# A change to a kernel

A Trainium2 kernel in raw Bass for eight cores. Each change is traced through the code before it is run; then its result is given, and at the end why.

## The inputs

From the reference program:

~~~python
kernel_name = 'mk_seq_preln_d1_jaxref_r8_b2f98b'
_drawn_inputs = setup_inputs
def setup_inputs(seed: int=0):
    np.random.seed(seed)
    _w = jnp.asarray
    def _L0_attn_setup():
        import jax, jax.numpy as jnp
        import numpy as np
        N_HEADS = 32
        ROPE_THETA = 10000.0
        def _rope_cos_sin(sl, head_dim, dtype):
            inv_freq = 1.0 / ROPE_THETA ** (jnp.arange(0, head_dim, 2, dtype=jnp.float32) / head_dim)
            pos = jnp.arange(sl, dtype=jnp.float32)
            freqs = pos[:, None] * inv_freq[None, :]
            emb = jnp.concatenate([freqs, freqs], axis=-1)
            return (jnp.cos(emb).astype(dtype), jnp.sin(emb).astype(dtype))
        def _rotate_half(x):
            h = x.shape[-1] // 2
            return jnp.concatenate([-x[..., h:], x[..., :h]], axis=-1)
        key = jax.random.key(seed)
        ks = jax.random.split(key, 5)
        bs, sl, hs = (2, 256, 512)
        scale = hs ** (-0.5)
        return {'hidden_states': jax.random.normal(ks[0], (bs, sl, hs), jnp.float32), 'wq': jax.random.normal(ks[1], (hs, hs), jnp.float32) * scale, 'wk': jax.random.normal(ks[2], (hs, hs), jnp.float32) * scale, 'wv': jax.random.normal(ks[3], (hs, hs), jnp.float32) * scale, 'wo': jax.random.normal(ks[4], (hs, hs), jnp.float32) * scale}
    _L0_attn_in = _L0_attn_setup()
    def _L0_ffn_setup():
        import jax, jax.numpy as jnp
        import numpy as np
        import math
        B, S, IN, OUT = (4, 256, 512, 512)
        E, R, K = (8, 64, 128)
        SCALE = 64.0 / 64.0
        MULTIPLIER = 1.0
        key = jax.random.key(seed)
        ks = jax.random.split(key, 6)
        return {'x': jax.random.normal(ks[0], (B, S, IN), jnp.float32), 'W_org': jax.random.normal(ks[1], (OUT, IN), jnp.float32) * 0.02, 'lora_down': jax.random.normal(ks[2], (E, IN, R), jnp.float32) * 0.02, 'lora_up': jax.random.normal(ks[3], (E, R, OUT), jnp.float32) * 0.02, 'lora_keys': jax.random.normal(ks[4], (E, K), jnp.float32), 'Wq': jax.random.normal(ks[5], (K, IN), jnp.float32) * 0.02}
    _L0_ffn_in = _L0_ffn_setup()
    _d = {'L0_attn_hidden_states': _L0_attn_in['hidden_states'], 'L0_attn_wq': _L0_attn_in['wq'], 'L0_attn_wk': _L0_attn_in['wk'], 'L0_attn_wv': _L0_attn_in['wv'], 'L0_attn_wo': _L0_attn_in['wo'], 'L0_ffn_W_org': _L0_ffn_in['W_org'], 'L0_ffn_lora_down': _L0_ffn_in['lora_down'], 'L0_ffn_lora_up': _L0_ffn_in['lora_up'], 'L0_ffn_lora_keys': _L0_ffn_in['lora_keys'], 'L0_ffn_Wq': _L0_ffn_in['Wq']}
    _x0 = _d['L0_attn_hidden_states']
    _d['L0_attn_hidden_states'] = jax.random.normal(jax.random.fold_in(jax.random.key(seed), 1), (2, 1024, 512), dtype=_x0.dtype)
    del _x0
    return _d
def setup_inputs(seed=0):
    import zlib
    import numpy as np
    out = dict(_drawn_inputs(seed))
    spreads = {}
    factors = {'L0_ffn_lora_keys': 23.6, 'L0_ffn_Wq': 27.221}
    for name, (base, spread) in spreads.items():
        noise = np.random.default_rng([zlib.crc32(name.encode()), seed]).standard_normal(out[name].shape)
        drawn = base * np.exp(spread * noise) if base else spread * noise
        out[name] = jnp.asarray(drawn.astype(out[name].dtype))
    for name, factor in factors.items():
        out[name] = (out[name] * factor).astype(out[name].dtype)
    return out
~~~

## The kernel

This version passes the check below. Parts that the changes do not touch are left out, as marked.

~~~python
from contextlib import ExitStack
import concourse.bass as bass
from concourse import mybir
ALU = mybir.AluOpType
ACT = mybir.ActivationFunctionType
AX = mybir.AxisListType
F32 = mybir.dt.float32
F32R = mybir.dt.float32r
BF16 = mybir.dt.bfloat16
P = 128
CORES = 8
HEADS = 32
THETA = 10000.0
EPS = 1e-5
EXPERTS, RANK, KEY = 8, 64, 128
EARLY_BLOCKS = {1: [(0, 0)], 2: [(0, 1)], 3: [(1, 0)], 4: [(1, 1)], 9: [(0, 2)], 10: [(1, 2)], 11: [(2, 0), (2, 1)]}
DMA = 16
def wait(eng, sem, value):
    if value > 0:
        eng.wait_ge(sem, value)
# ... lines 21 to 25 left out
        s.DC = dim // P
        s.CT = 512
        s.NC = seq // s.CT
        s.TT = s.CT // P
        s.KT = seq // P
        s.SG = HEADS // 16
        s.NU = 2 * s.SG
        s.GH = 4
        s.G = HEADS // s.GH
# ... lines 35 to 39 left out
MP = 2
RING = 3
def exact_product(pe, out, a_hi, a_lo, b_hi, b_lo, first, last, **how):
    pe.matmul(out, a_hi, b_hi, start=first, stop=False, **how)
    pe.matmul(out, a_hi, b_lo, start=False, stop=False, **how)
    return pe.matmul(out, a_lo, b_hi, start=False, stop=last, **how)
# ... lines 46 to 57 left out
class Stacks:
    def __init__(s, nc, z, sb, sem):
# ... lines 60 to 65 left out
        s.parts = {n: nc.dram_tensor(f"{n}_parts", [z.NC * z.G, 3, 2, z.HALF, z.GH, z.CT], BF16,
# ... lines 67 to 71 left out
    def load(s, sp, g, tc):
        z, par = s.z, g % RING
        own_q, own_k = (s.parts[n][g + tc * z.G].rearrange("s f e h t -> (s f e) (h t)") for n in "qk")
        row = 0
        for part, n in Q_RUNS:
# ... lines 77 to 79 left out
        row = 0
        for part, times in K_PARTS:
# ... lines 82 to 87 left out
class RowMax:
# ... lines 89 to 91 left out
        s.z, s.c, s.stacks = z, c, stacks
# ... lines 93 to 122 left out
        s.before = s.turn_at[0, z.NC - 1] + 1
# ... lines 124 to 132 left out
    def fill(s, pe, banks, lo, hi):
        z = s.z
        for k in range(lo, hi):
# ... lines 136 to 146 left out
            for j in range(heads):
                mm = pe.matmul(bank[:, j * width:(j + 1) * width], s.stacks.q[par][0:z.ROWS, qc, h0 + j, qt * P:(qt + 1) * P],
                               s.stacks.k[par][0:z.ROWS, kc, h0 + j, 0:width],
                               start=(j == 0), stop=(kc < qc), skip_group_check=True)
            if kc == qc:
                last_keys = bank[:, 0:heads * width].rearrange("p (h k) -> p h k", h=heads)[:, :, width - P:]
                after = s.c["causal"][:, :].rearrange("p (a k) -> p a k", a=1).broadcast_to([P, heads, P])
                mm = pe.matmul(last_keys, s.c["ident_b"][:, :], after, start=False, stop=True, skip_group_check=True)
            mm.then_inc(s.s_item, 1)
    def negate(s, dve, g, qc):
        base = MP * (s.z.NC * g + qc)
        m = s.top[:, g % 2, qc].rearrange("p h t -> p (h t)")
        part = [s.neg[:, qc, n].rearrange("p h t -> p (h t)") for n in range(MP)]
# ... lines 160 to 163 left out
    def take(s, dve, banks, lo, hi):
        z = s.z
        for k in range(lo, hi):
# ... lines 167 to 174 left out
            to = (s.top2[:, par] if kc < qc else s.top[:, par, qc])[:, h:h + heads, qt]
# ... lines 176 to 192 left out
class Values:
# ... lines 194 to 199 left out
    def copy(s, pool, g, chunk):
        z = s.z
        to = s.group[g % 2][:, chunk * z.TT:(chunk + 1) * z.TT, :, 0:z.HD]
        pool.tensor_copy(to.rearrange("p t h f -> p (t h) f"),
                         s.all[:, chunk, g].rearrange("p t (h f) -> p (t h) f", f=z.HD)).then_inc(s.s_group, 1)
    def residual(s):
        return s.all[:, :, :, :, :].rearrange("p c g t f -> p (c g t f)").rearrange("p (n d) -> p n d", n=s.z.KT)
class Finish:
    def __init__(s, nc, z, c, sb, sem):
        s.z, s.c = z, c
        s.LAST = z.G // 2 - 1
# ... lines 211 to 233 left out
        s.bounce = nc.dram_tensor("out_by_group", [z.G, z.GH, 2 * z.HD, z.S], F32, kind="Internal").ap()
        s.inverse = nc.dram_tensor("inverse_by_group", [z.G, z.GH, z.S], F32, kind="Internal").ap()
    def rows_out(s, sp, g):
        sp.wait_ge(s.s_raw, s.z.NC * (g + 1))
        sp.dma_start(s.bounce[g].rearrange("h r t -> (h r) t"),
                     s.raw[:, :, :].rearrange("p c t -> p (c t)")).then_inc(s.s_bounce, DMA)
    def sums_in(s, sp, g):
        z = s.z
        sp.wait_ge(s.s_bounce, DMA * (g + 1))
        wait(sp, s.s_back, DMA * g)
        sp.dma_start(s.sums[:, :], s.bounce[g][:, z.HD].rearrange("h (x y) -> h x y", x=P // z.GH)).then_inc(s.s_sums, DMA)
    def rows_in(s, sp, g):
        z, half = s.z, 64 * (g % 2)
        sp.wait_ge(s.s_bounce, DMA * (g + 1))
        wait(sp, s.s_div, g // 2)
        sp.dma_start(s.num[half:half + 64, :], s.bounce[g][:, 0:z.HD]).then_inc(s.s_num, DMA)
    def invert(s, dve, g):
        dve.wait_ge(s.s_sums, DMA * (g + 1))
        dve.reciprocal(s.sums[:, :], s.sums[:, :]).then_inc(s.s_inv, 1)
    def inverse_out(s, sp, g):
        sp.wait_ge(s.s_inv, g + 1)
        sp.dma_start(s.inverse[g].rearrange("h (x y) -> h x y", x=P // s.z.GH), s.sums[:, :]).then_inc(s.s_back, DMA)
    def inverse_in(s, sp, g):
        z, half = s.z, 64 * (g % 2)
        sp.wait_ge(s.s_back, DMA * (g + 1))
        one = s.inverse[g:g + 1].rearrange("a h t -> h a t").broadcast_to([z.GH, z.HD, z.S])
        sp.dma_start(s.inv[half:half + 64, :], one).then_inc(s.s_spread, DMA)
    def divide(s, eng, pair):
        eng.wait_ge(s.s_num, DMA * (2 * pair + 2))
        eng.wait_ge(s.s_spread, DMA * (2 * pair + 2))
        wait(eng, s.s_lo, pair)
        eng.tensor_tensor(s.attn[:, :], s.num[:, :], s.inv[:, :], ALU.mult).then_inc(s.s_div, 1)
    def upper(s, eng, copy, pair):
        eng.wait_ge(s.s_div, pair + 1)
        copy(s.hi[:, pair, :], s.attn[:, :]).then_inc(s.s_hi, 1)
    def lower(s, eng, pair):
        eng.wait_ge(s.s_hi, pair + 1)
        eng.tensor_tensor(s.lo[:, pair, :], s.attn[:, :], s.hi[:, pair, :].bitcast(F32), ALU.subtract).then_inc(s.s_lo, 1)
    def divide_first(s, dve):
        dve.wait_ge(s.s_num, DMA * (s.z.G - 1))
        dve.wait_ge(s.s_spread, DMA * (s.z.G - 1))
        dve.wait_ge(s.s_lo, s.LAST)
        dve.tensor_tensor(s.attn[0:64, :], s.num[0:64, :], s.inv[0:64, :], ALU.mult).then_inc(s.s_div, 1)
    def upper_first(s, dve):
        dve.wait_ge(s.s_div, s.LAST + 1)
        dve.tensor_copy(s.hi[0:64, s.LAST, :], s.attn[0:64, :]).then_inc(s.s_hi, 1)
    def lower_first(s, dve):
        dve.wait_ge(s.s_hi, s.LAST + 1)
        dve.tensor_tensor(s.lo[0:64, s.LAST, :], s.attn[0:64, :], s.hi[0:64, s.LAST, :].bitcast(F32),
                          ALU.subtract).then_inc(s.s_lo, 1)
    def turn_last(s, pe, chunk, bank):
        z = s.z
        pe.wait_ge(s.s_raw, z.NC * (z.G - 1) + chunk + 1)
        for t in range(z.TT):
            mm = pe.transpose(bank[:, t * P:(t + 1) * P], s.raw[:, chunk, t * P:(t + 1) * P], s.c["ident"][:, :])
        mm.then_inc(s.s_turned, 1)
    def divide_last(s, dve, chunk, bank):
# ... lines 291 to 295 left out
        wait(dve, s.s_rows, chunk)
        each = s.inv_last[:, :, :].rearrange("p t (h a) -> p (t h) a", a=1).broadcast_to([P, z.TT * z.GH, z.HD])
        dve.tensor_tensor(s.attn_last[:, :, :, :].rearrange("p t h f -> p (t h) f"),
                          rows[:, :, :, 0:z.HD].rearrange("p t h f -> p (t h) f"), each, ALU.mult).then_inc(s.s_last, 1)
    def turn_back(s, pe, chunk, bank):
        pe.wait_ge(s.s_last, chunk + 1)
        for t in range(s.z.TT):
            mm = pe.matmul(bank[64:, t * P:(t + 1) * P], s.attn_last[:, t].rearrange("p h f -> p (h f)"), s.c["ident"][:, :],
                           start=True, stop=True)
        mm.then_inc(s.s_rows, 1)
    def cols(s, chunk):
        return slice(chunk * s.z.CT, (chunk + 1) * s.z.CT)
    def upper_last(s, eng, copy, chunk, bank):
        eng.wait_ge(s.s_rows, chunk + 1)
        copy(s.hi[64:, s.LAST, s.cols(chunk)], bank[64:, :]).then_inc(s.s_hi, 1)
    def lower_last(s, dve, chunk, bank):
        cols = s.cols(chunk)
        dve.wait_ge(s.s_hi, s.LAST + chunk + 2)
        dve.tensor_tensor(s.lo[64:, s.LAST, cols], bank[64:, :], s.hi[64:, s.LAST, cols].bitcast(F32),
                          ALU.subtract).then_inc(s.s_lo, 1)
def project_tile(pe, z, c, finish, bank, n, blocks):
    cols = slice(n * P, (n + 1) * P)
    for k in blocks:
        pe.wait_ge(finish.s_lo, k + 1 + (n // z.TT + 1 if k == finish.LAST else 0))
        mm = exact_product(pe, bank, finish.hi[:, k, cols], finish.lo[:, k, cols], c["wo_hi"][:, k], c["wo_lo"][:, k],
                           k == 0, k == finish.LAST, skip_group_check=True)
    return mm
def layer_kernel(nc, z, x, w_in, rope, w_o, w_org, down_t, up, keys_t, wq, out):
    with ExitStack() as keep:
        def sb(name, shape, dt):
            return keep.enter_context(nc.sbuf_tensor(name, shape, dt))
        def sem(name):
            return keep.enter_context(nc.semaphore(name))
# ... lines 329 to 336 left out
        stacks = Stacks(nc, z, sb, sem)
        row_max = RowMax(nc, z, c, stacks, sb, sem)
        values = Values(z, sb, sem)
        project_phase(nc, z, c, x, w_in, rope, stacks, row_max, values)
# ... lines 341 to 343 left out
        for name in ("wo", "down"):
            for half in ("hi", "lo"):
                c[f"{name}_{half}"] = sb(f"{name}_{half}", [P, z.DC, z.D], F32R)
        finish = Finish(nc, z, c, sb, sem)
        stacks.third(sb)
        pairs = [keep.enter_context(nc.psum_tensor(f"bank_pair{n}", [P, 2, z.CT], F32)) for n in range(2)]
        singles = [keep.enter_context(nc.psum_tensor(f"bank{n}", [P, z.CT], F32)) for n in range(4, 8)]
        attention_phase(nc, z, c, x, (w_o, down_t, w_org, up, wq, keys_t), stacks, row_max, values, finish, pairs, singles)
        banks = [pair[:, n] for pair in pairs for n in range(2)] + [bank[:, :] for bank in singles]
        ffn_phase(nc, z, c, values, finish, banks, out)
def project_phase(nc, z, c, x, w_in, rope, stacks, row_max, values):
    NU = z.NU
    QKC = 2 * z.D
    with ExitStack() as ctx:
        def sb(name, shape, dt):
# ... lines 359 to 365 stand in the diff
        parts += [wraw[k][:, :].bitcast(BF16).rearrange("p (n e t) -> p n e t", n=3, e=2) for k in range(1, z.DC)]
        HOMES = len(parts)
        whi = sb("whi", [P, z.DC, 3 * z.D], F32R)
        wlo = sb("wlo", [P, z.DC, 3 * z.D], F32R)
        xhi = sb("xhi", [P, z.NC, z.DC, z.CT], F32R)
        xlo = sb("xlo", [P, z.NC, z.DC, z.CT], F32R)
        table = sb("table", [P, z.NC, 2, z.CT], F32)
        prod = sb("prod", [P, 2, 4, z.CT], F32)
        rot = sb("rot", [P, 2, 2, z.CT], F32)
        rest = wraw[0][:, 0:2 * z.CT].rearrange("p (e t) -> p e t", e=2)
        stats = sb("stats", [P, z.TT, 6], F32)
        mv = sb("mv", [P, z.TT, 2], F32)
        small = sb("small", [P, 4, z.TT], F32)
        pt = ctx.enter_context(nc.psum_tensor("pt", [P, 2, z.DC, P], F32))
        pu = ctx.enter_context(nc.psum_tensor("pu", [P, 2, 2, z.CT], F32))
        pv = ctx.enter_context(nc.psum_tensor("pv", [P, z.D], F32))
        spare = ctx.enter_context(nc.psum_tensor("spare_bank", [P, z.CT], F32))
        max_banks = [pt[:, n].rearrange("p k t -> p (k t)") for n in range(2)] + [spare[:, :]]
# ... lines 384 to 390 stand in the diff
        s_xn = sem("xn_ready")
        s_tr = sem("transposed")
        s_xhi = sem("xhi_ready")
        s_xlo = sem("xlo_ready")
        s_unit = sem("unit_projected")
        s_v = sem("v_projected")
        s_vout = sem("v_stored")
        s_prod = sem("products_ready")
        s_rot = sem("rotated")
        s_p1 = sem("part1_ready")
        s_rest = sem("rest_ready")
        s_p2 = sem("part2_ready")
        s_p3 = sem("part3_ready")
# ... lines 404 to 422 stand in the diff
                dst = to[g:g + z.GH, part, half].rearrange("g e h t -> g (e h) t")
                eng.dma_start(dst, parts[n % HOMES][:, part, half, :]).then_inc(s_put[n % HOMES], DMA)
# ... lines 425 to 465 stand in the diff
            eng.wait_ge(s_whi, n * z.DC + k + 1)
            eng.tensor_tensor(wlo[:, k, cols], wraw[k][:, cols], whi[:, k, cols].bitcast(F32), ALU.subtract).then_inc(s_wlo[n], 1)
        def part3(eng, n):
            eng.wait_ge(s_p2, n + 1)
            eng.tensor_tensor(parts[n % HOMES][:, 2], rest[:, :, :], parts[n % HOMES][:, 1], ALU.subtract).then_inc(s_p3, 1)
        def turned(i, t):
            return pu[:, 1, t - 2].rearrange("p (k t) -> p k t", k=z.DC) if i == 0 and t > 1 else pt[:, t % 2]
        def x_tile(buf, i, t):
            return buf[:, i, :, t * P:(t + 1) * P]
        @block.gpsimd
        def _(pool):
            pool.memset(c["ident"][:, :], 0.0).then_inc(s_setup, 1)
            pool.memset(c["ident_b"][:, :], 0.0).then_inc(s_setup, 1)
            pool.memset(c["causal"][:, :], 0.0).then_inc(s_setup, 1)
            pool.wait_ge(s_setup, 3)
            for m in (c["ident"], c["ident_b"]):
                pool.affine_select(out=m[:, :], in_=m[:, :], compare_op=ALU.not_equal, fill=1.0, base=0,
# ... lines 483 to 504 stand in the diff
                        pool.wait_ge(s_wlo[section], z.DC)
                wait(pool, s_p3, n)
                pool.wait_ge(s_p1, n + 1)
                pool.tensor_tensor(rest[:, :, :], rot[:, n % 2], parts[n % HOMES][:, 0], ALU.subtract).then_inc(s_rest, 1)
                if n >= POOL_PART3:
                    part3(pool, n)
            for n in range(2):
                for k in range(z.DC):
                    split_rest(pool, n, k)
            for n in range(2):
                pool.memset(values.group[n][:, :, :, z.HD:], 1.0).then_inc(values.s_ones, 1)
# ... lines 516 to 525 stand in the diff
                pool.wait_ge(s_vout, z.TT * (chunk + 1))
                values.copy(pool, 0, chunk)
        @block.scalar
        def _(act):
            def root(i):
                act.wait_ge(s_ln, LN_STEPS * i + 3)
                act.activation(small[:, 1], small[:, 0], ACT.Sqrt, scale=0.25).then_inc(s_sqrt, 1)
# ... lines 533 to 552 stand in the diff
            def whole_hi(n, blocks=range(z.DC)):
                act.wait_ge(s_wraw[n], DMA * z.DC)
                for k in blocks:
                    act.copy(whi[:, k, SECTIONS[n]], wraw[k][:, SECTIONS[n]]).then_inc(s_whi, 1)
            root(0)
            whole_hi(0, range(2))
            for t in range(z.TT):
                upper(0, t)
                if t < 2:
                    whole_hi(0, [t + 2])
# ... lines 563 to 580 stand in the diff
                    row_max.load_rows(act, 0, 0)
            row_max.load_rows(act, 0, 1)
        @block.vector
        def _(dve):
# ... lines 585 to 592 stand in the diff
                    ins = dve.bn_aggr(mv[:, t, :], stats[:, t, :])
                ins.then_inc(s_ln, 1)
                dve.wait_ge(s_ln, base + 2)
                dve.tensor_scalar(small[:, 0], mv[:, :, 1], EPS, None, ALU.add).then_inc(s_ln, 1)
            def ln_apply(i):
# ... lines 598 to 648 stand in the diff
            pe.wait_ge(c["s_const"], 3)
            def transpose(i, t):
                pe.wait_ge(s_xn, z.TT * i + t + 1)
                wait(pe, s_xlo, i * (z.TT + t - 1))
                for k in range(z.DC):
                    mm = pe.transpose(turned(i, t)[:, k, :], xn[:, t, k * P:(k + 1) * P], c["ident"][:, :])
                mm.then_inc(s_tr, 1)
            def first_half_unit(out, col):
                for k in range(z.DC):
                    pe.wait_ge(s_whi, k + 1)
                    pe.matmul(out, whi[:, k, col], xhi[:, 0, k], start=(k == 0), stop=False)
                for k in range(z.DC):
                    pe.wait_ge(s_wlo[0], k + 1)
                    pe.matmul(out, wlo[:, k, col], xhi[:, 0, k], start=False, stop=False)
                pe.wait_ge(s_xlo, z.TT)
# ... lines 664 to 691 stand in the diff
                    mm.then_inc(s_v, 1)
            def fill_maxima(lo, hi):
                for k in range(lo, hi):
                    if k == 0:
                        pe.wait_ge(s_xlo, z.KT)
                    row_max.fill(pe, max_banks, k, k + 1)
# ... lines 698 to 711 stand in the diff
            fill_maxima(MAX_CUTS[-1], row_max.before)
def attention_phase(nc, z, c, x, weights, stacks, row_max, values, finish, st, singles):
    STEPS = [(qc, kb) for qc in range(z.NC) for kb in range(z.TT * (qc + 1))]
    NS = len(STEPS)
    LAG = 2
    MASKED = [s for s, (qc, kb) in enumerate(STEPS) if kb >= z.TT * qc]
    WEIGHTS = ("wo", "down", "w_org", "up", "wq", "keys")
    def q0(step):
        qc, kb = STEPS[step]
        return max(0, kb - z.TT * qc) * P
    with ExitStack() as ctx:
        def sb(name, shape, dt):
            return ctx.enter_context(nc.sbuf_tensor(name, shape, dt))
        def sem(name):
            return ctx.enter_context(nc.semaphore(name))
        qs, ks = stacks.q, stacks.k
# ... lines 728 to 732 left out
        s_qk = stacks.s_qk
# ... lines 734 to 740 left out
        PAIRS_AHEAD = z.G // 2 - 2
        block = ctx.enter_context(nc.Block())
        def evacuate(eng, copy, g, qc):
            eng.wait_ge(s_pv, NS * g + (z.TT if qc == 0 else NS))
            wait(eng, finish.s_bounce, DMA * g)
            copy(finish.raw[:, qc, :], po[:, :]).then_inc(finish.s_raw, 1)
        @block.sync
        def _(sp):
            def load_stacks(g, tc):
                last_reader = NS - 1 if tc else NS - 1 - z.TT
                wait(sp, s_qk, 2 * (NS * (g - RING) + last_reader + 1))
                stacks.load(sp, g, tc)
            def load_residual():
                sp.wait_ge(values.s_group, z.NC * z.G)
                sp.dma_start(values.residual(), x.rearrange("(t p) d -> p t d", p=P)).then_inc(c["s_residual"], DMA)
            for g in range(z.G):
                if g == 0:
                    load_stacks(2, 0)
                if g + 2 < z.G:
                    load_stacks(g + 2, 1)
                if g == 0:
# ... lines 762 to 775 stand in the diff
            finish.rows_in(sp, z.G - 2)
            finish.inverse_in(sp, z.G - 2)
            load_residual()
        @block.gpsimd
        def _(pool):
            def mask(g, step):
                pool.wait_ge(s_exp, 2 * (NS * g + step) + 2)
                t = probs[step % RING][:, :, 0:P]
                pool.affine_select(out=t, in_=t, compare_op=ALU.is_ge, fill=0.0, base=0,
                                   pattern=[[0, z.GH], [1, P]], channel_multiplier=-1).then_inc(s_mask, 1)
            def split_rest(name, k):
                pool.wait_ge(s_hi, pieces.index((name, k)) + 1)
                pool.tensor_tensor(c[name + "_lo"][:, k], c[name][:, k], c[name + "_hi"][:, k].bitcast(F32),
                                   ALU.subtract).then_inc(s_lo, 1)
            pool.memset(stacks.k[2][z.ROWS:, :, :, :], 1.0).then_inc(stacks.s_ones, 1)
            pool.wait_ge(stacks.s_ones, 3)
            for g in range(z.G):
                pair = (g - 4) // 2
                for step in range(NS):
                    if step in MASKED:
                        mask(g, step)
                    if step == 3 and g + 1 < z.G:
                        wait(pool, s_pv, NS * g)
                        for chunk in range(z.NC):
                            values.copy(pool, g + 1, chunk)
                    if step == 4 and g % 2 == 0 and 0 <= pair < PAIRS_AHEAD:
                        finish.divide(pool, pair)
                    if step == 6 and g % 2 == 0 and 0 <= pair < PAIRS_AHEAD:
                        finish.lower(pool, pair)
                    if step == 4:
                        for name, k in SPLIT.get(g, ()):
                            split_rest(name, k)
        @block.scalar
        def _(act):
            def exps(g, step, pair):
                n = NS * g + step
                w = z.CT - q0(step)
                wait(act, s_pv, n - RING + 1)
# ... lines 814 to 816 left out
            for g in range(z.G):
                pair = (g - 4) // 2
                for step in range(NS):
                    if step == z.TT + LAG and g < z.G - 1:
                        evacuate(act, act.copy, g, 0)
                    exps(g, step, 0)
                    if step == LAG and 0 < g < z.G - 1:
                        evacuate(act, act.copy, g - 1, 1)
# ... lines 825 to 827 left out
                    if step == 5 and g % 2 == 0 and 0 <= pair < PAIRS_AHEAD:
                        finish.upper(act, act.copy, pair)
                    if step == 3 and g in SPLIT:
                        act.wait_ge(c["s_weights"], DMA * len(WEIGHTS))
                        for name, k in SPLIT[g]:
                            act.copy(c[name + "_hi"][:, k], c[name][:, k]).then_inc(s_hi, 1)
            evacuate(act, act.copy, z.G - 1, 1)
        @block.vector
        def _(dve):
            for g in range(z.G):
                for step in range(NS):
                    row_max.take(dve, max_banks, *row_max.slot(g, step))
                    if step == 8 and 0 < g < z.G - 1:
                        finish.invert(dve, g - 1)
            evacuate(dve, dve.tensor_copy, z.G - 2, 1)
            finish.divide(dve, PAIRS_AHEAD)
            finish.upper(dve, dve.tensor_copy, PAIRS_AHEAD)
            finish.lower(dve, PAIRS_AHEAD)
            finish.invert(dve, z.G - 2)
            evacuate(dve, dve.tensor_copy, z.G - 1, 0)
# ... lines 848 to 854 left out
        def _(pe):
            def scores(g, step, pair):
                n = NS * g + step
                qc, kb = STEPS[step]
                if kb == 0 and pair == 0:
                    pe.wait_ge(row_max.s_rows[qc], DMA * (g + 1))
                wait(pe, s_exp, 2 * n + pair - 1)
                for h in (2 * pair, 2 * pair + 1):
                    mm = pe.matmul(st[pair][:, h % 2, 0:z.CT - q0(step)],
                                   ks[g % RING][0:z.ROWS + MP, kb // z.TT, h, kb % z.TT * P:(kb % z.TT + 1) * P],
                                   qs[g % RING][0:z.ROWS + MP, qc, h, q0(step):], start=True, stop=True)
                mm.then_inc(s_qk, 1)
            def weigh(g, step):
# ... lines 868 to 872 left out
                if kb == 0:
                    wait(pe, finish.s_raw, z.NC * g + qc)
                    if qc == 0:
                        pe.wait_ge(values.s_group, z.NC * (g + 1))
                for h in range(z.GH):
                    mm = pe.matmul(po[32 * h:32 * h + 32, q0(step):], vg[g % 2][:, kb, h, :],
                                   probs[step % RING][:, h, 0:z.CT - q0(step)],
                                   start=(kb == 0), stop=(kb == z.TT * (qc + 1) - 1))
                mm.then_inc(s_pv, 1)
            def fill_up(step):
# ... lines 883 to 886 left out
                for n, k in EARLY_BLOCKS.get(step, ()):
                    if k == 0:
                        pe.wait_ge(row_max.s_taken, len(row_max.items))
                        if early[n] is turned:
                            pe.wait_ge(finish.s_lo, finish.LAST + 2)
                    project_tile(pe, z, c, finish, early[n][:, :], n, [k])
            pe.wait_ge(values.s_ones, 2)
            pe.wait_ge(stacks.s_ones, 2)
            for g in range(z.G):
# ... lines 896 to 913 left out
def ffn_phase(nc, z, c, values, finish, bank, out):
    ER = z.ER
    NT = z.KT
    BT = z.TT
# ... lines 918 to 920 left out
    with ExitStack() as ctx:
        def sb(name, shape, dt):
            return ctx.enter_context(nc.sbuf_tensor(name, shape, dt))
        def sem(name):
            return ctx.enter_context(nc.semaphore(name))
# ... lines 926 to 931 left out
        xn, ot, w_t = c["wo"], c["down"][:, 0:z.NC, :], c["down"][:, z.NC, :]
        stats = sb("stats2", [P, NT, 6], F32)
        mv = sb("mv2", [P, NT, 2], F32)
        small = sb("small2", [P, 4, NT], F32)
# ... lines 936 to 944 left out
        py = [bank[n] for n in (7, 5, 6, 4, 2, 3, 0, 1)]
# ... lines 946 to 957 left out
        s_xn = sem("xn2_ready")
        s_tr = sem("transposed2")
        s_xhi = sem("x2t_hi_ready")
        s_xlo = sem("x2t_lo_ready")
# ... lines 962 to 971 left out
        s_wlo = sem("w_ffn_lo_ready")
# ... lines 973 to 987 left out
        def _(sp):
# ... lines 989 to 993 left out
        def _(pool):
            pool.memset(ones[:, :], 1.0).then_inc(s_ones, 1)
        @block.scalar
        def _(act):
# ... lines 998 to 1003 left out
            def sum_tokens(n):
                for k in range(z.DC):
                    ins = act.activation(tile(xt_lo, n)[:, k], turns[n % BT][:, k], ACT.Copy, accum_out=tile_sums[:, k, n:n + 1])
# ... lines 1007 to 1031 left out
        def _(dve):
            def add(n):
# ... lines 1034 to 1036 left out
                ins = dve.bn_stats(stats[:, n, :], row_tile(n))
                if any(n == tiles[-1] for tiles in BATCHES):
                    ins.then_inc(s_ln, 1)
            def variance(b):
                dve.wait_ge(s_ln, LN_STEPS * b + 1)
                for n in BATCHES[b]:
                    ins = dve.bn_aggr(mv[:, n, :], stats[:, n, :])
# ... lines 1044 to 1052 left out
            def lower(n):
                dve.wait_ge(s_xhi, n + 1)
                if n < LATE:
                    dve.wait_ge(s_part, n + 1)
                dve.tensor_tensor(tile(xt_lo, n), turns[n % BT], tile(xt_hi, n).bitcast(F32),
                                  ALU.subtract).then_inc(s_xlo, 1)
# ... lines 1059 to 1111 left out
            for k in range(z.DC):
                cols = slice(k * P, (k + 1) * P)
# ... lines 1114 to 1120 left out
        def _(pe):
# ... lines 1122 to 1126 left out
            def transpose(n):
                pe.wait_ge(s_xn, n + 1)
                wait(pe, s_xlo, n - BT + 1)
                for k in range(z.DC):
                    mm = pe.transpose(turns[n % BT][:, k, :], xn[:, n % BT, k * P:(k + 1) * P], c["ident"][:, :])
                mm.then_inc(s_tr, 1)
# ... lines 1133 to 1144 left out
            for k in range(z.DC):
                mm = pe.matmul(pm[:, k * EXPERTS:(k + 1) * EXPERTS], c["wq"][:, 0, k * P:(k + 1) * P], c["keys"][:, 0, :],
# ... lines 1147 to 1155 left out
            for n in range(LATE, NT):
                pe.wait_ge(s_xn, n + 1)
                for k in range(z.DC):
                    mm = pe.matmul(psum[:, k:k + 1], xn[:, n % BT, k * P:(k + 1) * P], ones_column,
# ... lines 1160 to 1163 left out
            for k in range(z.DC):
                mm = pe.matmul(scores, total[:, k:k + 1], gate_w[:, k], start=(k == 0), stop=(k == z.DC - 1))
# ... lines 1166 to 1171 left out
            for r in range(ER):
                pe.wait_ge(s_ulo, r + 1)
                mm = exact_product(pe, pd, up_hi[:, r], up_lo[:, r], down[0][:, r], down[1][:, r], r == 0, r == ER - 1)
# ... lines 1175 to 1179 left out
            for chunk, cols in enumerate(HALVES):
                for k in range(z.DC):
                    if chunk == 0:
                        pe.wait_ge(s_wlo, k + 1)
                    mm = exact_product(pe, pout[chunk], wf_hi[:, k], wf_lo[:, k], xt_hi[:, k, cols], xt_lo[:, k, cols],
# ... lines 1185 to 1231 left out
~~~

## The check

Each version is built for the chip and then run in the instruction-level simulator with its race detector on. The run must end, and the outputs must be finite and agree with the reference within bounds. A version can fail by a data race, a semaphore race, a deadlock, NaN or inf, wrong values, a read of memory that it has not written, or a refusal by the build. The simulator fills memory that was never written with NaN and refuses most reads of bytes that still belong to an earlier tile.

## Change 1, to the kernel above

~~~diff
--- before.py
+++ after.py
@@ -359,7 +359,8 @@
             return ctx.enter_context(nc.sbuf_tensor(name, shape, dt))
         def sem(name):
             return ctx.enter_context(nc.semaphore(name))
-        xin = stacks.q[0][:, :, :, :].rearrange("p c h t -> p (c h t)").bitcast(F32).rearrange("p (t d) -> p t d", t=z.TT)
+        xin = [stacks.q[i][:, :, :, :].rearrange("p c h t -> p (c h t)").bitcast(F32).rearrange("p (t d) -> p t d", t=z.TT)
+               for i in range(z.NC)]
         xn = stacks.k[0][:, :, :, :].rearrange("p c h t -> p (c h t)").bitcast(F32).rearrange("p (t d) -> p t d", t=z.TT)
         wraw = [sb(f"w_in{k}", [P, 3 * z.D], F32) for k in range(z.DC)]
         parts = [sb(f"parts{n}", [P, 3, 2, z.CT], BF16) for n in range(2)]
@@ -384,7 +385,7 @@
         s_wraw = [sem(f"wraw_loaded{n}") for n in range(3)]
         s_whi = sem("whi_ready")
         s_wlo = [sem(f"wlo_ready{n}") for n in range(3)]
-        s_x = [sem(f"x_loaded{t}") for t in range(z.TT)]
+        s_x = [[sem(f"x_loaded{i}_{t}") for t in range(z.TT)] for i in range(z.NC)]
         s_table = [sem(f"table_loaded{i}") for i in range(z.NC)]
         s_ln = sem("ln_small")
         s_sqrt = sem("sqrt_ready")
@@ -404,19 +405,21 @@
         s_put = [sem(f"parts_stored{n}") for n in range(HOMES)]
         s_setup = sem("pool_setup")
         LN_STEPS = 3 + NEWTON_STEPS
-        POOL_PART3 = NU * z.NC - 2
         SECTIONS = [slice(n * z.D, (n + 1) * z.D) for n in range(3)]
-        ORDER = [(0, 1, 2, 3), (0, 2, 1, 3)]
-        SOON = NU + 1
+        UNITS = [(i, u) for first in range(z.SG) for i in range(z.NC) for u in range(first, NU, z.SG)]
+        LAST = len(UNITS) - 1
+        SOON = NU - 1
+        POOL_PART3 = LAST - 1
+        V_BLOCKS = {1: [1], 2: [2], 3: [3, 0]}
         CUTS = z.KT * z.DC
-        EARLY_CUTS = CUTS // 2
+        EARLY_CUTS = CUTS // 4
         MAX_CUTS = [(row_max.turn_at[0, 0] - 5) * max(0, n - EARLY_CUTS) // (CUTS - EARLY_CUTS) for n in range(CUTS + 1)]
         block = ctx.enter_context(nc.Block())
         v_banks = [pv[:, :]] + [pu[:, n // 2, n % 2, :] for n in range(4)]
         def v_bank(n):
             return v_banks[n % len(v_banks)]
-        def store_part(eng, i, p, part):
-            n, u = NU * i + p, ORDER[i][p]
+        def store_part(eng, n, part):
+            i, u = UNITS[n]
             to = stacks.parts["qk"[u // z.SG]]
             g = i * z.G + u % z.SG * z.GH
             for half in range(2):
@@ -425,41 +428,44 @@
         @block.sync
         def _(sp):
             def load_x(i):
-                wait(sp, s_xn, z.TT * i)
                 for t in range(z.TT):
                     row = i * z.CT + t * P
-                    sp.dma_start(xin[:, t, :], x[row:row + P, :]).then_inc(s_x[t], DMA)
-            def store_parts(i, p):
-                n = NU * i + p
+                    sp.dma_start(xin[i][:, t, :], x[row:row + P, :]).then_inc(s_x[i][t], DMA)
+            def load_w(n):
+                for k in range(z.DC):
+                    sp.dma_start(wraw[k][:, SECTIONS[n]], w_in[k * P:(k + 1) * P, SECTIONS[n]]).then_inc(s_wraw[n], DMA)
+            def load_table(i):
+                sp.dma_start(table[:, i], rope[i]).then_inc(s_table[i], DMA)
+            def store_parts(n):
                 sp.wait_ge(s_p2, n + 1)
-                store_part(sp, i, p, 1)
+                store_part(sp, n, 1)
                 sp.wait_ge(s_p3, n + 1)
-                store_part(sp, i, p, 2)
+                store_part(sp, n, 2)
             def load_first_stacks(g, tc):
                 sp.wait_ge(s_xn, z.KT)
                 sp.wait_ge(s_tr, z.KT)
-                first = [NU * tc + p for p in range(NU) if ORDER[tc][p] % z.SG == 0]
-                for n in first:
+                for n in range(NU // z.SG * tc, NU // z.SG * (tc + 1)):
                     sp.wait_ge(s_put[n % HOMES], 6 * DMA * (n // HOMES + 1))
                 stacks.load(sp, g, tc)
             load_x(0)
-            for n, cols in enumerate(SECTIONS):
-                for k in range(z.DC):
-                    sp.dma_start(wraw[k][:, cols], w_in[k * P:(k + 1) * P, cols]).then_inc(s_wraw[n], DMA)
-                if n < z.NC:
-                    sp.dma_start(table[:, n], rope[n]).then_inc(s_table[n], DMA)
+            load_w(0)
+            load_table(0)
+            load_w(1)
             load_x(1)
-            for p in range(NU):
-                store_parts(0, p)
-            store_parts(1, 0)
+            load_table(1)
+            load_w(2)
+            for n in range(NU - 1):
+                store_parts(n)
             load_first_stacks(0, 0)
-            store_parts(1, 1)
+            store_parts(NU - 1)
             load_first_stacks(0, 1)
+            store_parts(NU)
             load_first_stacks(1, 0)
-            store_parts(1, 2)
-            store_parts(1, 3)
+            store_parts(NU + 1)
             load_first_stacks(1, 1)
-            for n in range(NU * z.NC - HOMES, NU * z.NC):
+            for n in range(NU + 2, len(UNITS)):
+                store_parts(n)
+            for n in range(len(UNITS) - HOMES, len(UNITS)):
                 sp.wait_ge(s_put[n % HOMES], 6 * DMA * (n // HOMES + 1))
         def split_rest(eng, n, k):
             cols = SECTIONS[n]
@@ -483,22 +489,14 @@
                                    pattern=[[-1, P]], channel_multiplier=1).then_inc(c["s_const"], 1)
             pool.affine_select(out=c["causal"][:, :], in_=c["causal"][:, :], compare_op=ALU.is_ge, fill=-3e38,
                                base=0, pattern=[[-1, P]], channel_multiplier=1).then_inc(c["s_const"], 1)
-            def rotate(i):
-                for u in range(NU):
-                    n = NU * i + u
-                    pr, ro = prod[:, u % 2], rot[:, u % 2]
-                    wait(pool, s_p1, n - 1)
-                    wait(pool, s_rest, n - 1)
-                    pool.wait_ge(s_prod, 2 * n + 1)
-                    pool.tensor_tensor(ro[:, 0], pr[:, 0], pr[:, 1], ALU.subtract).then_inc(s_rot, 1)
-                    pool.wait_ge(s_prod, 2 * n + 2)
-                    pool.tensor_tensor(ro[:, 1], pr[:, 2], pr[:, 3], ALU.add).then_inc(s_rot, 1)
-                    if n and n - 1 != SOON:
-                        rest_of(n - 1)
-                    if n == SOON:
-                        rest_of(n)
-                if i == z.NC - 1:
-                    rest_of(NU * z.NC - 1)
+            def rotate(n):
+                pr, ro = prod[:, n % 2], rot[:, n % 2]
+                wait(pool, s_p1, n - 1)
+                wait(pool, s_rest, n - 1)
+                pool.wait_ge(s_prod, 2 * n + 1)
+                pool.tensor_tensor(ro[:, 0], pr[:, 0], pr[:, 1], ALU.subtract).then_inc(s_rot, 1)
+                pool.wait_ge(s_prod, 2 * n + 2)
+                pool.tensor_tensor(ro[:, 1], pr[:, 2], pr[:, 3], ALU.add).then_inc(s_rot, 1)
             def rest_of(n):
                 if n == 0:
                     for section in range(2):
@@ -516,10 +514,15 @@
             pool.wait_ge(values.s_ones, 2)
             pool.memset(stacks.k[1][z.ROWS:, :, :, :], 1.0).then_inc(stacks.s_ones, 1)
             pool.wait_ge(stacks.s_ones, 1)
-            rotate(0)
-            rotate(1)
+            for n in range(len(UNITS)):
+                rotate(n)
+                if n and n - 1 != SOON:
+                    rest_of(n - 1)
+                if n == SOON:
+                    rest_of(n)
+            rest_of(LAST)
             pool.wait_ge(s_tr, z.KT)
-            pool.wait_ge(s_p3, NU * z.NC)
+            pool.wait_ge(s_p3, len(UNITS))
             pool.memset(stacks.k[0][z.ROWS:, :, :, :], 1.0).then_inc(stacks.s_ones, 1)
             pool.wait_ge(stacks.s_ones, 2)
             for chunk in range(z.NC):
@@ -533,20 +536,20 @@
             def upper(i, t):
                 act.wait_ge(s_tr, z.TT * i + t + 1)
                 act.copy(x_tile(xhi, i, t), turned(i, t)).then_inc(s_xhi, 1)
-            def part1(i, u):
-                n = NU * i + u
+            def part1(n):
                 wait(act, s_put[n % HOMES], 6 * DMA * (n // HOMES))
-                if n == 2:
-                    for section in range(3):
+                if 2 <= n < HOMES:
+                    for section in range(2):
                         act.wait_ge(s_wlo[section], z.DC)
+                    act.wait_ge(s_wlo[2], n - 1)
                 act.wait_ge(s_rot, 2 * n + 2)
                 act.copy(parts[n % HOMES][:, 0], rot[:, n % 2]).then_inc(s_p1, 1)
-            def part2(i, u):
-                act.wait_ge(s_rest, NU * i + u + 1)
-                act.copy(parts[(NU * i + u) % HOMES][:, 1], rest[:, :, :]).then_inc(s_p2, 1)
-            def store_first_part(i, u):
-                act.wait_ge(s_p1, NU * i + u + 1)
-                store_part(act, i, u, 0)
+            def part2(n):
+                act.wait_ge(s_rest, n + 1)
+                act.copy(parts[n % HOMES][:, 1], rest[:, :, :]).then_inc(s_p2, 1)
+            def store_first_part(n):
+                act.wait_ge(s_p1, n + 1)
+                store_part(act, n, 0)
             def store_v(n):
                 act.wait_ge(s_v, n + 1)
                 act.copy(values.all[:, n // z.TT, :, n % z.TT, :], v_bank(n).rearrange("p (g f) -> p g f", g=z.G)).then_inc(s_vout, 1)
@@ -563,18 +566,17 @@
             whole_hi(1)
             root(1)
             whole_hi(2)
-            for i in range(z.NC):
-                for p in range(NU):
-                    if i == 0 and p in (1, 2):
-                        upper(1, 2 * p - 2)
-                        upper(1, 2 * p - 1)
-                    part1(i, p)
-                    if NU * i + p and NU * i + p - 1 != SOON:
-                        part2(i, p - 1)
-                    if NU * i + p == SOON:
-                        part2(i, p)
-                    store_first_part(i, p)
-            part2(z.NC - 1, NU - 1)
+            for n in range(len(UNITS)):
+                if n < 2:
+                    upper(1, 2 * n)
+                    upper(1, 2 * n + 1)
+                part1(n)
+                if n and n - 1 != SOON:
+                    part2(n - 1)
+                if n == SOON:
+                    part2(n)
+                store_first_part(n)
+            part2(LAST)
             for n in range(z.KT):
                 store_v(n)
                 if n == z.KT - 2:
@@ -585,8 +587,8 @@
             def ln_stats(i):
                 base = LN_STEPS * i
                 for t in range(z.TT):
-                    dve.wait_ge(s_x[t], DMA * (i + 1))
-                    ins = dve.bn_stats(stats[:, t, :], xin[:, t, :])
+                    dve.wait_ge(s_x[i][t], DMA)
+                    ins = dve.bn_stats(stats[:, t, :], xin[i][:, t, :])
                 ins.then_inc(s_ln, 1)
                 dve.wait_ge(s_ln, base + 1)
                 for t in range(z.TT):
@@ -598,51 +600,45 @@
                 rsqrt_newton(dve, [small[:, n] for n in range(4)], s_ln, LN_STEPS * i + 3, s_sqrt, i + 1)
                 wait(dve, s_tr, z.TT * i)
                 for t in range(z.TT):
-                    dve.tensor_scalar(xn[:, t, :], xin[:, t, :], mv[:, t, 0:1], small[:, 3, t:t + 1],
+                    dve.tensor_scalar(xn[:, t, :], xin[i][:, t, :], mv[:, t, 0:1], small[:, 3, t:t + 1],
                                       ALU.subtract, ALU.mult).then_inc(s_xn, 1)
             def lower(i, t):
                 dve.wait_ge(s_xhi, z.TT * i + t + 1)
                 dve.tensor_tensor(x_tile(xlo, i, t), turned(i, t), x_tile(xhi, i, t).bitcast(F32),
                                   ALU.subtract).then_inc(s_xlo, 1)
-            def products(i, u, half):
-                n = NU * i + u
-                a, b = pu[:, u % 2, 0, :], pu[:, u % 2, 1, :]
-                if half == 0:
-                    dve.wait_ge(s_unit, n + 1)
-                    wait(dve, s_rot, 2 * n - 2)
-                    dve.tensor_tensor(prod[:, u % 2, 0], a, table[:, i, 0], ALU.mult)
-                    dve.tensor_tensor(prod[:, u % 2, 1], b, table[:, i, 1], ALU.mult).then_inc(s_prod, 1)
-                else:
-                    dve.tensor_tensor(prod[:, u % 2, 2], b, table[:, i, 0], ALU.mult)
-                    dve.tensor_tensor(prod[:, u % 2, 3], a, table[:, i, 1], ALU.mult).then_inc(s_prod, 1)
-            def units(i, first=0):
-                dve.wait_ge(s_table[i], DMA)
-                for u in range(first, NU):
-                    products(i, u, 0)
-                    products(i, u, 1)
-                    if i == 0 and u in (1, 2):
-                        lower(1, 2 * u - 2)
-                        lower(1, 2 * u - 1)
-                    if (i, u) == (0, 1):
-                        for k in range(z.DC):
-                            split_rest(dve, 2, k)
-                    n = NU * i + u
-                    if 2 <= n <= SOON:
-                        part3(dve, n - 2)
-                    if n == SOON:
-                        part3(dve, n - 1)
-                        part3(dve, n)
+            def products(n):
+                i, to = UNITS[n][0], prod[:, n % 2]
+                a, b = pu[:, n % 2, 0, :], pu[:, n % 2, 1, :]
+                dve.wait_ge(s_unit, n + 1)
+                wait(dve, s_rot, 2 * n - 2)
+                dve.tensor_tensor(to[:, 0], a, table[:, i, 0], ALU.mult)
+                dve.tensor_tensor(to[:, 1], b, table[:, i, 1], ALU.mult).then_inc(s_prod, 1)
+                dve.tensor_tensor(to[:, 2], b, table[:, i, 0], ALU.mult)
+                dve.tensor_tensor(to[:, 3], a, table[:, i, 1], ALU.mult).then_inc(s_prod, 1)
             ln_stats(0)
             ln_apply(0)
             for t in range(z.TT):
                 lower(0, t)
             ln_stats(1)
             dve.wait_ge(s_table[0], DMA)
-            products(0, 0, 0)
-            products(0, 0, 1)
+            products(0)
             ln_apply(1)
-            units(0, first=1)
-            units(1)
+            lower(1, 0)
+            lower(1, 1)
+            for n in range(1, len(UNITS)):
+                if n == 2:
+                    dve.wait_ge(s_table[1], DMA)
+                products(n)
+                if n == 1:
+                    lower(1, 2)
+                    lower(1, 3)
+                for k in V_BLOCKS.get(n, ()):
+                    split_rest(dve, 2, k)
+                if 2 <= n <= SOON or n > SOON + 2:
+                    part3(dve, n - 2)
+                if n == SOON:
+                    part3(dve, n - 1)
+                    part3(dve, n)
             row_max.take(dve, max_banks, 0, row_max.before)
         @block.tensor
         def _(pe):
@@ -664,28 +660,30 @@
                 for k in range(z.DC):
                     mm = pe.matmul(out, whi[:, k, col], xlo[:, 0, k], start=False, stop=(k == z.DC - 1))
                 return mm
-            def unit(i, p):
-                n, u = NU * i + p, ORDER[i][p]
+            def unit(n):
+                i, u = UNITS[n]
                 wait(pe, s_prod, 2 * n - 2)
+                if n == z.NC:
+                    pe.wait_ge(s_xlo, z.KT)
                 for half in range(2):
                     col = slice(u * 2 * P + half * P, u * 2 * P + (half + 1) * P)
                     if n == 0 and half == 0:
                         mm = first_half_unit(pu[:, 0, 0, :], col)
                         continue
                     for k in range(z.DC):
-                        if i == 0 and half == 0 and u % z.SG == 0:
-                            pe.wait_ge(s_wlo[u // z.SG], k + 1)
-                        mm = exact_product(pe, pu[:, p % 2, half, :], whi[:, k, col], wlo[:, k, col],
+                        if n < 2 and half == 0:
+                            pe.wait_ge(s_wlo[n], k + 1)
+                        mm = exact_product(pe, pu[:, n % 2, half, :], whi[:, k, col], wlo[:, k, col],
                                            xhi[:, i, k], xlo[:, i, k], k == 0, k == z.DC - 1)
                 mm.then_inc(s_unit, 1)
             def project_v(n, k):
                 i, t = divmod(n, z.TT)
                 if k == 0 and 0 < n < len(v_banks):
-                    pe.wait_ge(s_prod, 2 * (NU * z.NC - 2 + (n - 1) // 2 + 1))
+                    pe.wait_ge(s_prod, 2 * (LAST + (n - 1) // 2))
                 elif k == 0 and n:
                     pe.wait_ge(s_vout, n - len(v_banks) + 1)
                 if n == 0:
-                    pe.wait_ge(s_wlo[2], k + 1)
+                    pe.wait_ge(s_wlo[2], z.DC)
                 mm = exact_product(pe, v_bank(n), x_tile(xhi, i, t)[:, k], x_tile(xlo, i, t)[:, k],
                                    whi[:, k, QKC:], wlo[:, k, QKC:], k == 0, k == z.DC - 1)
                 if k == z.DC - 1:
@@ -698,14 +696,11 @@
             for t in range(z.TT):
                 transpose(0, t)
             pe.wait_ge(s_xhi, z.TT)
-            for i in range(z.NC):
-                if i > 0:
-                    pe.wait_ge(s_xlo, z.TT * (i + 1))
-                for p in range(NU):
-                    unit(i, p)
-                    if i == 0 and p in (1, 2):
-                        transpose(1, 2 * p - 2)
-                        transpose(1, 2 * p - 1)
+            for n in range(len(UNITS)):
+                unit(n)
+                if n < 2:
+                    transpose(1, 2 * n)
+                    transpose(1, 2 * n + 1)
             for cut in range(CUTS):
                 project_v(cut // z.DC, cut % z.DC)
                 fill_maxima(MAX_CUTS[cut], MAX_CUTS[cut + 1])
@@ -762,14 +757,18 @@
                     sp.wait_ge(row_max.s_rows[1], DMA)
                     for name, src in zip(WEIGHTS, weights):
                         sp.dma_start(c[name][:, :, :], src.rearrange("(a p) n -> p a n", p=P)).then_inc(c["s_weights"], DMA)
-                if g > 1:
+                if 1 < g < z.G - 1:
                     finish.inverse_out(sp, g - 2)
                 if g > 0:
                     finish.rows_out(sp, g - 1)
                     finish.sums_in(sp, g - 1)
-                if g > 1:
+                if 1 < g < z.G - 1:
                     finish.rows_in(sp, g - 2)
                     finish.inverse_in(sp, g - 2)
+                if g == z.G - 2:
+                    finish.inverse_out(sp, g - 1)
+                    finish.rows_in(sp, g - 1)
+                    finish.inverse_in(sp, g - 1)
                 if g + 3 < z.G:
                     load_stacks(g + 3, 0)
             finish.inverse_out(sp, z.G - 2)
~~~

### Trace

1. The diff, in order.
 - `xin` becomes two views, over `stacks.q[0]` and `stacks.q[1]`. `s_x` becomes a 2 by 4 list.
 - New `UNITS`, `LAST`, `SOON`, `POOL_PART3`, `V_BLOCKS`, `EARLY_CUTS`.
 - SP: x, weight and table loads are reordered, `wait(sp, s_xn, ...)` is removed, and stores are interleaved with first stack loads by unit number.
 - Pool: `rotate(n)` and `rest_of` in one loop. ACT: `part1/part2` by n, with a `s_wlo[2]` wait of n - 1.
 - DVE: products per unit, V splits spread out, part3 placement. PE: `unit(n)`, the `s_xlo` wait at n = 2, transposes after units 0 and 1, V waits.
 - Attention, SP: the group 5 inverse moves from g = 7 to g = 6.

2. Constants. seq 1024 and dim 512 give NC 2, TT 4, KT 8, DC 4, SG 2, NU 4, G 8. UNITS = (0,0),(0,2),(1,0),(1,2),(0,1),(0,3),(1,1),(1,3), all eight once. LAST 7, SOON 3, POOL_PART3 6. HOMES is 2 + 3 = 5: homes 2, 3, 4 are `wraw[1..3]`.

3. New memory: xin[1] in `q[1]`. A row is 2·4·512 bf16 = 8192 bytes, equal to 4·512 fp32. Its writer is `load_x(1)`, its readers `ln_stats(1)` (behind `s_x[1][t]` 16) and `ln_apply(1)`. What overwrites it? `stacks.load` for g = 1, after `sp.wait_ge(s_xn, z.KT)` = 8, which is the last ln_apply(1) read. Pool's memset touches `k[1]`, not q. The allocation lines of Stacks are left out, but `RING` indexing and the k[1] use show two buffers exist here.

4. The removed s_xn wait also ordered `ln_stats(1)` behind the reads of `mv` and `small` in ln_apply(0). Does something else now? DVE runs `lower(0, 3)` first, which waits s_xhi 4; ACT `upper(0,3)` waits s_tr 4; PE `transpose(0,3)` waits s_xn 4. So all four applies have completed before bn_stats of i = 1 starts. The chain holds without the old load wait.

5. x half 1 through transposes. PE: unit 0, transpose(1,0) (s_xn 5, s_xlo 3), transpose(1,1) (6, 4), unit 1, transpose(1,2) (7, 5), transpose(1,3) (8, 6), unit 2. pt[0] is reused at t = 2 after s_xlo 5, meaning lower(1,0) is finished. DVE: products(0), ln_apply(1), lower(1,0), lower(1,1), products(1), lower(1,2), lower(1,3). ACT: upper(1,0), upper(1,1), part1(0), upper(1,2), upper(1,3), part1(1). Cycle? upper(1,2) needs unit 1, which needs wlo[1] from Pool, split before rotate(0). products(1) needs unit 1 only. No cycle. Unit 2 reads xhi/xlo of i = 1 after s_xlo 8. Unit 1 writes pu[:,1], which held turned(0,2) and turned(0,3); `pe.wait_ge(s_xlo, z.TT)` in unit 0 frees it.

6. Weights. Unit 1 is u = 2, columns 512 and up, section 1, waiting `s_wlo[1]`; split_rest of section 1 itself waits s_whi. Units 4 to 7 use sections already waited for. Table: i = 1 is first read at n = 2 after `dve.wait_ge(s_table[1], DMA)`.

7. Homes over wraw. part1(2) overwrites wraw[1], with s_wlo[2] >= 1. V_BLOCKS order is k = 1, 2, 3, 0, so value 1 means k = 1 split; n = 3 gives 2, k = 2; n = 4 gives 3, k = 3. Correct in each case. Is `rest` over wraw[0] columns 0 to 1023 disturbed by splitting k = 0 late? That split reads columns 1024 to 1535, disjoint. project_v(0) waits s_wlo[2] = 4, necessary since k = 0 comes last.

8. Pool, ACT and DVE handshakes.
 - n = 2: rotate(2), rest_of(1) needs s_p3 1; DVE does part3(0) after products(2), with s_p2 1 from ACT at n = 1.
 - n = 3: Pool rest_of(2), rest_of(3) need s_p3 2 and 3; DVE part3(1), (2), (3) need s_p2 2, 3, 4; ACT part2(2), part2(3) need s_rest 3, 4. Each link depends on an earlier one.
 - n = 5: rest_of(4) needs s_p3 4, present.
 - n = 6: rest_of(5) needs s_p3 5, DVE part3(4) after products(6), s_p2 5 from ACT at n = 5.
 - n = 7: products(7) needs s_rot 12, met by rotate(5). rest_of(6) needs s_p3 6, part3(5), s_p2 6 from ACT at n = 6. Pool part3(6), rest_of(7), part3(7) finish.
 Every unit gets one part3: DVE 0 to 5, Pool 6 and 7. Pool's first increment follows a wait for 6, so the count is ordered.
 `rot` and `prod` slots n % 2 are freed by s_p1/s_rest n-1 and s_rot 2n-2, both covering unit n-2.

9. SP stores. Six DMAs of 16 per unit make 96. part1(5) waits s_put[0] 96, which store_parts(0) and ACT's first part supply; part1(7) waits s_put[2] 96, supplied by store_parts(2), before any load. load_first_stacks(tc 0) needs units 0, 1; tc 1 needs 2, 3: the u = 0 and u = 2 units holding groups 0 to 3. store_parts(3) precedes the tc 1 load. Can unit 5's increments satisfy a wait for unit 0? They start only after 96. Final waits cover n = 3 to 7, hence 192 on homes 0, 1, 2. Groups 4 to 7 are therefore in DRAM before attention loads them.

10. V banks and maxima. project_v(1) waits s_prod 14: products(6) has read pu[:,0]. n = 3 waits 16 for pu[:,1]. n = 5 waits s_vout 1. fill k = 0 waits s_xlo 8, releasing both pt banks. EARLY_CUTS 8 starts fills sooner; MAX_CUTS still ends at the same bound. DVE reaches `take` without depending on V, and SP's stack loads do not depend on PE after the units. RowMax.fill's own waits are left out.

11. Attention, g = 6 on SP: inverse_out(4) needs s_inv 5 (invert(4) at g = 5); rows_out(5) needs s_raw 12; sums_in(5) needs s_back 80; rows_in(4) needs s_div 2, Pool's divide(1) at step 4, fed by groups 0 to 3. Then inverse_out(5) needs s_inv 6, DVE invert(5) at g = 6 step 8, whose sums are already loading. rows_in(5) fills the other half, s_div 2. No stack load remains at g = 6, so blocking SP starves nobody; ACT's evacuate(6,0) needs s_bounce 96, issued earlier.
 At g = 7: rows_out(6) needs s_raw 14 from DVE's evacuate(6,1). sums_in(6) waits s_back 96, protecting `sums`. divide(2) waits 96 on s_num and s_spread, both complete sets. rows_in(6) waits s_div 3 before touching half 0, and inverse_in(6) follows on SP. Groups 0 to 6 are each handled once.

12. Shared counts: s_num at 64 for divide(1) cannot be met by group 4, since rows_in(4) waits s_div 2 first; inverse_in(4) sits behind the same wait. Four semaphores are added, small against the 256 on the core, of which some are reserved.

13. Weighing. No fault emerges. The riskiest new access is x half 1 in `stacks.q[1]`, closed by `sp.wait_ge(s_xn, z.KT)`; next is the lost mv ordering, closed through `lower(0, 3)`. Remaining doubt lies in the left-out Stacks and RowMax lines. The forecast is a pass.

Verdict before the run: it passes the check (chance of passing: 88 in 100).

### Result

The version passed the check. It also gave the right result on a Trainium2 chip.

## Why change 1 passed

A near version failed with a semaphore race:

~~~text
SemaphoreRace: SP (I-65) increments semaphore 126:x_loaded0 from 16 to 32 and is not ordered after DVE (I-414)'s wait for it >= 16, which can be met by SP (I-52) (incremented it to 16) and also by this update: on hardware the wait may pass after either.
~~~

From that version to this one:

~~~diff
--- before.py
+++ after.py
@@ -386,5 +386,5 @@
         s_whi = sem("whi_ready")
         s_wlo = [sem(f"wlo_ready{n}") for n in range(3)]
-        s_x = [sem(f"x_loaded{t}") for t in range(z.TT)]
+        s_x = [[sem(f"x_loaded{i}_{t}") for t in range(z.TT)] for i in range(z.NC)]
         s_table = [sem(f"table_loaded{i}") for i in range(z.NC)]
         s_ln = sem("ln_small")
@@ -431,5 +431,5 @@
                 for t in range(z.TT):
                     row = i * z.CT + t * P
-                    sp.dma_start(xin[i][:, t, :], x[row:row + P, :]).then_inc(s_x[t], DMA)
+                    sp.dma_start(xin[i][:, t, :], x[row:row + P, :]).then_inc(s_x[i][t], DMA)
             def load_w(n):
                 for k in range(z.DC):
@@ -588,5 +588,5 @@
                 base = LN_STEPS * i
                 for t in range(z.TT):
-                    dve.wait_ge(s_x[t], DMA * (i + 1))
+                    dve.wait_ge(s_x[i][t], DMA)
                     ins = dve.bn_stats(stats[:, t, :], xin[i][:, t, :])
                 ins.then_inc(s_ln, 1)
~~~

The change drops `wait(sp, s_xn, z.TT * i)` from `load_x` and gives half 1 its own buffer, `xin[1]`. Both halves of x can now be in flight at once. The easiest break was the shared completion counter.

The near version kept `.then_inc(s_x[t], DMA)` for both halves. The message shows the result: the SP DMA I-65 raises `x_loaded0` from 16 to 32, unordered after DVE's wait I-414 for at least 16, which I-52 or I-65 can meet. That wait is `dve.wait_ge(s_x[t], DMA * (i + 1))` at i = 0, so `bn_stats` could start before half 0 has landed. A separate buffer does not help.

In the kernel before the change, half 1 was loaded only after `s_xn` reached 4, and so after DVE's half 0 waits. Now `s_x = [[sem(f"x_loaded{i}_{t}") for t in range(z.TT)] for i in range(z.NC)]` gives each load one semaphore, and `dve.wait_ge(s_x[i][t], DMA)` can be met only by that load.

The deciding rule is in the message. The DMA skill page agrees: two DMAs in flight on one semaphore can together fill a count, so each in-flight slot needs its own. The near version's effect on a chip is not run.

The trace in hindsight. The forecast was right, but no step tests the decisive point. Step 1 notes that `s_x` becomes 2 by 4 and step 3 that half 1 waits on `s_x[1][t]` at 16. Neither asks what a shared counter would do once the `s_xn` wait is gone.

Step 4 takes up that removed wait, for `mv` and `small` only, and closes it correctly through `lower(0, 3)`. Step 12 considers shared counts for `s_num` and not for x.

Steps 3 and 10 lean on left-out Stacks and RowMax lines. The pass, in the simulator and on a chip, settles those doubts for this version.

To carry over. When a change removes the wait that kept a second round of DMA loads behind the first, check whether both rounds increment one semaphore. Where a wait for the first round alone can also be met by the second round's increments, a separate destination buffer needs a separate semaphore as well, unless the second round's increments are ordered after the first round's waits or after the increments those waits count.
